# Dedicated load/store streams and a software-pipelined Vector-engine order for the first attention-score phase (att1)

A Trainium2 kernel in raw Bass, reviewed for correctness before it was run.

## The reference

~~~python
import numpy as np
import jax
import jax.numpy as jnp
def _softmax(x, axis=-1):
    return jax.nn.softmax(x, axis=axis)
def _gelu(x):
    return jax.nn.gelu(x, approximate=True)
def _silu(x):
    return jax.nn.silu(x)
def _sigmoid(x):
    return jax.nn.sigmoid(x)
def _layernorm(x, axis=-1, eps=1e-05):
    m = jnp.mean(x, axis=axis, keepdims=True)
    v = jnp.var(x, axis=axis, keepdims=True)
    return (x - m) / jnp.sqrt(v + eps)
def _scatter_add(tgt, idx, src, axis=0):
    return tgt.at[idx].add(src)
def _segment_sum(src, seg, n):
    return jax.ops.segment_sum(src, seg, n)
kernel_name = 'mk_gnn_preln_d4_gnn_r64_111ab1'
def setup_inputs(seed: int=0):
    np.random.seed(seed)
    _w = jnp.asarray
    def _rec_inputs():
        import jax
        import jax.numpy as jnp
        _gk = jax.random.key(seed)
        x = -0.000202 + 1 * jax.random.normal(jax.random.fold_in(_gk, 1), (100000, 64), jnp.float32)
        src = jax.random.randint(jax.random.fold_in(_gk, 2), (50000,), 0, 100000, jnp.int32)
        dst = jax.random.randint(jax.random.fold_in(_gk, 3), (50000,), 0, 100000, jnp.int32)
        _o = jnp.argsort(dst, stable=True)
        src = src[_o]
        dst = dst[_o]
        edge_type_16 = jax.random.randint(jax.random.fold_in(_gk, 13), (50000,), 0, 16, jnp.int32)
        return (x, src, dst, edge_type_16)
    x, src, dst, edge_type_16 = _rec_inputs()
    def _L0_gnn_setup():
        import jax, jax.numpy as jnp
        import numpy as np
        N_NODES = 100000
        N_EDGES = 15625
        D_IN = 64
        D_OUT = 64
        N_RELS = 16
        key = jax.random.key(seed)
        k1, k2, k3, k4, k5 = jax.random.split(key, 5)
        feat = jax.random.normal(k1, (N_NODES, D_IN), dtype=jnp.float32)
        weight = jax.random.normal(k2, (N_RELS, D_IN, D_OUT), dtype=jnp.float32) * 0.05
        src = jax.random.randint(k3, (N_EDGES,), 0, N_NODES)
        dst = jax.random.randint(k4, (N_EDGES,), 0, N_NODES)
        etypes = jax.random.randint(k5, (N_EDGES,), 0, N_RELS)
        return {'feat': feat, 'weight': weight, 'src': src, 'dst': dst, 'etypes': etypes}
    _L0_gnn_all = _L0_gnn_setup()
    _L0_gnn_in = {k: v for k, v in _L0_gnn_all.items() if k in ('weight',)}
    del _L0_gnn_all
    def _L1_gnn_setup():
        import jax, jax.numpy as jnp
        import numpy as np
        N_NODES = 100000
        N_EDGES = 25000
        D = 64
        N_LAYERS = 3
        def _sage_conv(x, src, dst, Wl, Wr, b, n_nodes):
            msgs = x[src]
            summed = jax.ops.segment_sum(msgs, dst, num_segments=n_nodes)
            cnt = jax.ops.segment_sum(jnp.ones(src.shape[0], x.dtype), dst, num_segments=n_nodes)
            agg = summed / jnp.maximum(cnt, 1.0)[:, None]
            return agg @ Wl + x @ Wr + b
        key = jax.random.key(seed)
        k1, k2, k3, k4 = jax.random.split(key, 4)
        x = jax.random.normal(k1, (N_NODES, D), dtype=jnp.float32)
        edge_index = jax.random.randint(k2, (2, N_EDGES), 0, N_NODES, dtype=jnp.int64)
        scale = 1.0 / np.sqrt(D)
        Wl = jax.random.normal(k3, (N_LAYERS, D, D), dtype=jnp.float32) * scale
        Wr = jax.random.normal(k4, (N_LAYERS, D, D), dtype=jnp.float32) * scale
        b = jnp.zeros((N_LAYERS, D), dtype=jnp.float32)
        return {'x': x, 'edge_index': edge_index, 'Wl': Wl, 'Wr': Wr, 'b': b}
    _L1_gnn_all = _L1_gnn_setup()
    _L1_gnn_in = {k: v for k, v in _L1_gnn_all.items() if k in ('Wl', 'Wr', 'b')}
    del _L1_gnn_all
    def _L2_gnn_setup():
        import jax, jax.numpy as jnp
        import numpy as np
        N_NODES = 100000
        N_EDGES = 25000
        D_IN = 64
        D_OUT = 64
        key = jax.random.key(seed)
        k1, k2, k3, k4, k5 = jax.random.split(key, 5)
        feat = jax.random.normal(k1, (N_NODES, D_IN), dtype=jnp.float32)
        weight1 = jax.random.normal(k2, (D_IN, D_OUT), dtype=jnp.float32) * (1.0 / np.sqrt(D_IN))
        weight2 = jax.random.normal(k3, (D_IN, D_OUT), dtype=jnp.float32) * (1.0 / np.sqrt(D_IN))
        src = jax.random.randint(k4, (N_EDGES,), 0, N_NODES, dtype=jnp.int32)
        dst = jax.random.randint(k5, (N_EDGES,), 0, N_NODES, dtype=jnp.int32)
        return {'feat': feat, 'weight1': weight1, 'weight2': weight2, 'src': src, 'dst': dst}
    _L2_gnn_all = _L2_gnn_setup()
    _L2_gnn_in = {k: v for k, v in _L2_gnn_all.items() if k in ('weight1', 'weight2')}
    del _L2_gnn_all
    def _L3_gnn_setup():
        import jax, jax.numpy as jnp
        import numpy as np
        N, E_RAND, F_IN = (50000, 12500, 64)
        H1, C1 = (4, 32)
        H2, C2 = (1, 64)
        NEG_SLOPE = 0.2
        def gatv2(x, edge_index, Wl, bl, Wr, br, att, bias, H, C, concat):
            n = x.shape[0]
            src, dst = (edge_index[0], edge_index[1])
            xl = (x @ Wl.T + bl).reshape(n, H, C)
            xr = (x @ Wr.T + br).reshape(n, H, C)
            s = jax.nn.leaky_relu(xl[src] + xr[dst], NEG_SLOPE)
            e = jnp.einsum('ehc,hc->eh', s, att)
            m = jax.ops.segment_max(e, dst, num_segments=n)
            p = jnp.exp(e - m[dst])
            z = jax.ops.segment_sum(p, dst, num_segments=n)
            alpha = p / (z[dst] + 1e-16)
            out = jax.ops.segment_sum(xl[src] * alpha[:, :, None], dst, num_segments=n)
            out = out.reshape(n, H * C) if concat else out.mean(axis=1)
            return out + bias
        key = jax.random.key(seed)
        ks = jax.random.split(key, 16)
        er = jax.random.randint(ks[0], (2, E_RAND), 0, N)
        sl = jnp.tile(jnp.arange(N, dtype=er.dtype)[None, :], (2, 1))
        edge_index = jnp.concatenate([er, sl], axis=1)
        x = jax.random.normal(ks[1], (N, F_IN), dtype=jnp.float32)
        def lin(k, fan_out, fan_in):
            s = 1.0 / np.sqrt(fan_in)
            return jax.random.normal(k, (fan_out, fan_in), dtype=jnp.float32) * s
        inp = {'x': x, 'edge_index': edge_index, 'Wl1': lin(ks[2], H1 * C1, F_IN), 'bl1': jnp.zeros((H1 * C1,), jnp.float32), 'Wr1': lin(ks[3], H1 * C1, F_IN), 'br1': jnp.zeros((H1 * C1,), jnp.float32), 'att1': jax.random.normal(ks[4], (H1, C1), dtype=jnp.float32) * (1.0 / np.sqrt(C1)), 'bias1': jnp.zeros((H1 * C1,), jnp.float32), 'Wl2': lin(ks[5], H2 * C2, H1 * C1), 'bl2': jnp.zeros((H2 * C2,), jnp.float32), 'Wr2': lin(ks[6], H2 * C2, H1 * C1), 'br2': jnp.zeros((H2 * C2,), jnp.float32), 'att2': jax.random.normal(ks[7], (H2, C2), dtype=jnp.float32) * (1.0 / np.sqrt(C2)), 'bias2': jnp.zeros((C2,), jnp.float32)}
        return inp
    _L3_gnn_all = _L3_gnn_setup()
    _L3_gnn_in = {k: v for k, v in _L3_gnn_all.items() if k in ('Wl1', 'bl1', 'Wr1', 'br1', 'att1', 'bias1', 'Wl2', 'bl2', 'Wr2', 'br2', 'att2', 'bias2')}
    del _L3_gnn_all
    return {'x': x, 'src': src, 'dst': dst, 'edge_type_16': edge_type_16, 'L0_gnn_weight': _L0_gnn_in['weight'], 'L1_gnn_Wl': _L1_gnn_in['Wl'], 'L1_gnn_Wr': _L1_gnn_in['Wr'], 'L1_gnn_b': _L1_gnn_in['b'], 'L2_gnn_weight1': _L2_gnn_in['weight1'], 'L2_gnn_weight2': _L2_gnn_in['weight2'], 'L3_gnn_Wl1': _L3_gnn_in['Wl1'], 'L3_gnn_bl1': _L3_gnn_in['bl1'], 'L3_gnn_Wr1': _L3_gnn_in['Wr1'], 'L3_gnn_br1': _L3_gnn_in['br1'], 'L3_gnn_att1': _L3_gnn_in['att1'], 'L3_gnn_bias1': _L3_gnn_in['bias1'], 'L3_gnn_Wl2': _L3_gnn_in['Wl2'], 'L3_gnn_bl2': _L3_gnn_in['bl2'], 'L3_gnn_Wr2': _L3_gnn_in['Wr2'], 'L3_gnn_br2': _L3_gnn_in['br2'], 'L3_gnn_att2': _L3_gnn_in['att2'], 'L3_gnn_bias2': _L3_gnn_in['bias2']}
def reference(x, src, dst, edge_type_16, L0_gnn_weight, L1_gnn_Wl, L1_gnn_Wr, L1_gnn_b, L2_gnn_weight1, L2_gnn_weight2, L3_gnn_Wl1, L3_gnn_bl1, L3_gnn_Wr1, L3_gnn_br1, L3_gnn_att1, L3_gnn_bias1, L3_gnn_Wl2, L3_gnn_bl2, L3_gnn_Wr2, L3_gnn_br2, L3_gnn_att2, L3_gnn_bias2):
    import jax
    import jax.numpy as jnp
    def _L0_gnn_ref(feat, weight, src, dst, etypes):
        import jax, jax.numpy as jnp
        import numpy as np
        N_NODES = 100000
        N_EDGES = 15625
        D_IN = 64
        D_OUT = 64
        N_RELS = 16
        h = feat[src]
        n_rels = weight.shape[0]
        e, d_out = (h.shape[0], weight.shape[2])
        def step(m, rw):
            r, w_r = rw
            mask = jnp.where(etypes == r, 1.0, 0.0).astype(h.dtype)
            m = m + mask[:, None] * (h @ w_r)
            return (m, None)
        m0 = jnp.zeros((e, d_out), dtype=h.dtype)
        m, _ = jax.lax.scan(step, m0, (jnp.arange(n_rels), weight))
        out = jax.ops.segment_sum(m, dst, num_segments=feat.shape[0])
        return out
    def _L1_gnn_ref(x, edge_index, Wl, Wr, b):
        import jax, jax.numpy as jnp
        import numpy as np
        N_NODES = 100000
        N_EDGES = 25000
        D = 64
        N_LAYERS = 3
        def _sage_conv(x, src, dst, Wl, Wr, b, n_nodes):
            msgs = x[src]
            summed = jax.ops.segment_sum(msgs, dst, num_segments=n_nodes)
            cnt = jax.ops.segment_sum(jnp.ones(src.shape[0], x.dtype), dst, num_segments=n_nodes)
            agg = summed / jnp.maximum(cnt, 1.0)[:, None]
            return agg @ Wl + x @ Wr + b
        src, dst = (edge_index[0], edge_index[1])
        n = x.shape[0]
        h = x
        for i in range(N_LAYERS - 1):
            h = _sage_conv(h, src, dst, Wl[i], Wr[i], b[i], n)
            h = jax.nn.relu(h)
        h = _sage_conv(h, src, dst, Wl[-1], Wr[-1], b[-1], n)
        return h
    def _L2_gnn_ref(feat, weight1, weight2, src, dst):
        import jax, jax.numpy as jnp
        import numpy as np
        N_NODES = 100000
        N_EDGES = 25000
        D_IN = 64
        D_OUT = 64
        N = feat.shape[0]
        ones_e = jnp.ones(src.shape[0], dtype=feat.dtype)
        out_deg = jnp.clip(jax.ops.segment_sum(ones_e, src, num_segments=N), 1.0)
        feat_n = feat * jax.lax.rsqrt(out_deg)[:, None]
        h_src = feat_n[src]
        copy_sum = jax.ops.segment_sum(h_src, dst, num_segments=N)
        inner_sum = jax.ops.segment_sum(h_src * feat_n[dst], dst, num_segments=N)
        rst = copy_sum @ weight1 + inner_sum @ weight2
        in_deg = jnp.clip(jax.ops.segment_sum(ones_e, dst, num_segments=N), 1.0)
        rst = rst * jax.lax.rsqrt(in_deg)[:, None]
        return rst
    def _L3_gnn_ref(x, edge_index, Wl1, bl1, Wr1, br1, att1, bias1, Wl2, bl2, Wr2, br2, att2, bias2):
        import jax, jax.numpy as jnp
        import numpy as np
        N, E_RAND, F_IN = (50000, 12500, 64)
        H1, C1 = (4, 32)
        H2, C2 = (1, 64)
        NEG_SLOPE = 0.2
        def gatv2(x, edge_index, Wl, bl, Wr, br, att, bias, H, C, concat):
            n = x.shape[0]
            src, dst = (edge_index[0], edge_index[1])
            xl = (x @ Wl.T + bl).reshape(n, H, C)
            xr = (x @ Wr.T + br).reshape(n, H, C)
            s = jax.nn.leaky_relu(xl[src] + xr[dst], NEG_SLOPE)
            e = jnp.einsum('ehc,hc->eh', s, att)
            m = jax.ops.segment_max(e, dst, num_segments=n)
            p = jnp.exp(e - m[dst])
            z = jax.ops.segment_sum(p, dst, num_segments=n)
            alpha = p / (z[dst] + 1e-16)
            out = jax.ops.segment_sum(xl[src] * alpha[:, :, None], dst, num_segments=n)
            out = out.reshape(n, H * C) if concat else out.mean(axis=1)
            return out + bias
        h = gatv2(x, edge_index, Wl1, bl1, Wr1, br1, att1, bias1, H1, C1, True)
        h = jax.nn.elu(h)
        out = gatv2(h, edge_index, Wl2, bl2, Wr2, br2, att2, bias2, H2, C2, False)
        return out
    edge_index = jnp.stack([src, dst])
    h = jnp.maximum(_layernorm(x, axis=-1), 0.0)
    x = x + _L0_gnn_ref(h, L0_gnn_weight, src, dst, edge_type_16)
    h = jnp.maximum(_layernorm(x, axis=-1), 0.0)
    x = x + _L1_gnn_ref(h, edge_index, L1_gnn_Wl, L1_gnn_Wr, L1_gnn_b)
    h = jnp.maximum(_layernorm(x, axis=-1), 0.0)
    x = x + _L2_gnn_ref(h, L2_gnn_weight1, L2_gnn_weight2, src, dst)
    h = jnp.maximum(_layernorm(x, axis=-1), 0.0)
    x = x + _L3_gnn_ref(h, edge_index, L3_gnn_Wl1, L3_gnn_bl1, L3_gnn_Wr1, L3_gnn_br1, L3_gnn_att1, L3_gnn_bias1, L3_gnn_Wl2, L3_gnn_bl2, L3_gnn_Wr2, L3_gnn_br2, L3_gnn_att2, L3_gnn_bias2)
    return x
_drawn_inputs = setup_inputs
def setup_inputs(seed=0):
    import zlib
    import numpy as np
    out = dict(_drawn_inputs(seed))
    spreads = {'L1_gnn_b': (0.0, 0.1),
     'L3_gnn_bl1': (0.0, 0.314),
     'L3_gnn_br1': (0.0, 0.8),
     'L3_gnn_bias1': (0.0, 0.1),
     'L3_gnn_bl2': (0.0, 0.1),
     'L3_gnn_br2': (0.0, 0.8),
     'L3_gnn_bias2': (0.0, 0.1)}
    factors = {'L3_gnn_Wr1': 8.0, 'L3_gnn_att1': 4.749, 'L3_gnn_Wr2': 8.0, 'L3_gnn_att2': 5.276}
    for name, (base, spread) in spreads.items():
        noise = np.random.default_rng([zlib.crc32(name.encode()), seed]).standard_normal(out[name].shape)
        drawn = base * np.exp(spread * noise) if base else spread * noise
        out[name] = jnp.asarray(drawn.astype(out[name].dtype))
    for name, factor in factors.items():
        out[name] = (out[name] * factor).astype(out[name].dtype)
    return out
~~~

## The kernel before

This version passed the check below.

Parts that the change does not touch are left out, as marked.

~~~python
from contextlib import ExitStack
import numpy as np
import concourse.bass as bass
from concourse import mybir
ALU = mybir.AluOpType
ACT = mybir.ActivationFunctionType
F32 = mybir.dt.float32
F16 = mybir.dt.float16
I32 = mybir.dt.int32
AX_X = mybir.AxisListType.X
P = 128
N = 100000
E = 50000
D = 64
D2 = 2 * D
C = 28
CHUNKS = 14
TURNS = CHUNKS // 2
TILES = C * CHUNKS
ROWS = P * TILES
G4 = 4
GROUPS = C // G4
PC = 14
PCHUNKS = TILES // PC
NP_ = 125
NT = N // NP_
NC = 20
NCHUNKS = NT // NC
NGROUPS = NC // G4
RELS = 16
HEADS = 4
HI = (N >> 8) + 1
LOB = 2
PAD = 131071
FAR = 131072.0
BIG = 1.0e30
EPS = 1.0e-5
WEIGHT_LOADS = 35
HSLOT = 3 * (HI + 1) + 2 * 256
HCOLS = 4
HTURNS = TILES // (2 * HCOLS)
(DF, DL, JP, JN, WH, PEN_P, PEN_N, CAP_P, CAP_N, FT_ROW, FT_HAS, FT_OUT, INV_FT, RSIN_FT, RSDST_FT,
 MISS, SCR, CNT_C) = range(18)
IX_FT, IX_FTG, IX_LASTQ, IX_LAST, IX_OUT, SCR_I, SCR_J, NEG = range(8)
# ... lines 45 to 56 left out
def build_program(nc, x, src, dst, etype, w0, wl, wr, wb, w1, w2, gwl1, gbl1, gwr1, gbr1, gatt1, gbias1,
                  gwl2, gbl2, gwr2, gbr2, gatt2, gbias2, out):
    with ExitStack() as ctx:
        def sb(name, shape, dt=F32):
            return ctx.enter_context(nc.sbuf_tensor(name, shape, dt))
        def dram(name, shape, dt=F32):
            return nc.dram_tensor(name, shape, dt, kind="Internal").ap()
# ... lines 64 to 89 left out
        EE = sb("EE", [P, 3 * HEADS, TILES])
        Ea, Eb, Ec = EE[:, 0:HEADS, :], EE[:, HEADS:2 * HEADS, :], EE[:, 2 * HEADS:, :]
        G = sb("G", [P, 2, C * D])
        XB = sb("XB", [P, 2, C * D])
        HH = sb("HH", [P, 2, C * D2])
        R = sb("R", [P, 2, C * D2])
        O = sb("O", [P, 2, C * D2])
        PG = sb("PG", [P, 2, PC * D])
        AT = sb("AT", [P, 2, 512])
        SX = sb("SX", [P, 2, 1024])
        XC = sb("XC", [P, C * D])
        SQ = sb("SQ", [P, C * D])
        IW = sb("IW", [P, 2, C], I32)
# ... lines 103 to 112 left out
        WD = sb("WD", [P, 3, D])
        WS = sb("WS", [P, 3, D2])
# ... lines 115 to 117 left out
        BS = sb("BS", [1, 3, D2])
        BG2 = sb("BG2", [1, D2])
        ATTD = sb("ATTD", [P, HEADS])
# ... lines 121 to 127 left out
        CARRY = sb("CARRY", [P, P])
# ... lines 129 to 132 left out
        VB = sb("VB", [P, D])
        PS = ctx.enter_context(nc.psum_tensor("PS", [P, 8, 512], F32))
        def sem(name):
            return ctx.enter_context(nc.semaphore(name))
# ... lines 137 to 144 left out
        XN = [HH[0:NP_, j // 2, j % 2 * C * D:j % 2 * C * D + NC * D] for j in range(4)]
        s_asked, s_moved = sem("sort_asked_of_pool"), sem("sort_rows_moved")
        s_move, s_place = sem("sort_dma_done"), [sem("records_placed0"), sem("records_placed1")]
        BITS = PAD.bit_length()
        SETUP_ASKS, PASS_ASKS = 3, 2
# ... lines 150 to 183 left out
        SM_STEPS = 17
# ... lines 185 to 195 left out
        SRC_UNITS, NODE_UNITS = lone_units(GROUPS, range(3)), lone_units(NGROUPS, [2])
        SRC_RING, NODE_RING = 2, 5
        CREDIT = 5
        PAIRS = C // 2
        SRC_AT = [O[:, k, C * D:C * D + 1024] for k in range(2)]
        NODE_AT = [SX[:, k, :] for k in range(2)]
        MASKED = [SX[:].rearrange("p b n -> p (b n)"), EE[:, 6:, :].rearrange("p k t -> p (k t)")[:, 0:2048]]
        TY = [tmp[:, b * C:(b + 1) * C] for b in range(2)]
# ... lines 204 to 212 left out
        LAYERS = [f"layer{k}" for k in range(4)]
# ... lines 214 to 223 left out
        BAR = {name: n for n, name in enumerate(["setup", "bins", "source", "dest", "nodes", "prep"])}
# ... lines 225 to 229 left out
        AHEAD = 2
        XL = [t.rearrange("p b n -> p (b n)") for t in (G[:], XB[:])]
        def chunk(t, c, width):
            return t[:, bass.ds(c * width, width)]
        def over(ap, n):
            return ap.unsqueeze(2).broadcast_to([ap.shape[0], ap.shape[1], n])
        def cut(ap, n=D):
            return ap.rearrange("p (m n) -> p m n", n=n)
        def paired(eng, turns, body, start=0):
            with eng.Fori(start, turns) as it:
                for b in range(2):
# ... lines 241 to 252 left out
        def _(sp):
            barrier = Barrier(sp)
            FULL = P - 1
            REST = E - FULL * TILES
# ... lines 257 to 290 left out
            def streams(phase, chunks, loads, stores, begin=None):
                def load(i, it, b):
                    if begin:
                        begin(i, it, b)
                    for to, of in loads(i, b):
                        sp.dma_start(to, of).then_inc(s_ld[b], 16)
                def store(i, it, b):
                    sp.wait_ge(s_done, before[phase, "done"] + 1 + i)
                    for to, of in stores(i, b):
                        sp.dma_start(to, of).then_inc(s_st[b], 16)
                    sp.wait_ge(s_st[b], before[phase, "st"] + 16 * len(stores(0, 0)) * (it + 1))
                for b in range(2):
                    load(b, 0, b)
# ... lines 304 to 314 left out
            CD = C * D
# ... lines 316 to 324 left out
            def load_nodes(i, j):
                sp.dma_start(XN[j], chunk(x_nodes, i, NC * D)).then_inc(s_xn[j], 16)
            def store_nodes(i, j, more=True):
                sp.wait_ge(s_done, before["nodes", "done"] + 1 + i)
                if more:
                    load_nodes(i + 4, j)
                sp.dma_start(chunk(out_nodes, i, NC * D), R[0:NP_, j % 2, 0:NC * D]).then_inc(s_st[j % 2], 16)
            for j in range(4):
                load_nodes(j, j)
# ... lines 334 to 338 left out
            for b in range(2):
                sp.wait_ge(s_st[b], before["nodes", "st"] + 16 * (NCHUNKS // 2))
            barrier()
            sp.wait_ge(s_prep, 4)
            sp.dma_start(lone_xl2, XC[:]).then_inc(s_lone, 16)
            sp.wait_ge(s_lone, 16)
            barrier()
            def layer_streams(phase, early, late, stores, early_free, finished, c_of=lambda i: i, totals=None):
                def load_early(i, it, b):
                    for to, of in early(c_of(i), b):
                        sp.dma_start(to, of).then_inc(s_ldg[b], 16)
                def load_late(i, it, b):
                    for to, of in late(c_of(i), b):
                        sp.dma_start(to, of).then_inc(s_ld[b], 16)
                def store(i, it, b):
                    finished(i, b)
                    for to, of in stores(c_of(i), b):
                        sp.dma_start(to, of).then_inc(s_st[b], 16)
                    sp.wait_ge(s_st[b], before[phase, "st"] + 16 * len(stores(0, 0)) * (it + 1))
                for b in range(2):
                    load_early(b, 0, b)
# ... lines 360 to 369 left out
                    load_late(i + 1, None, 1 - b)
                def store_totals(i, b):
                    if totals is not None:
                        sp.dma_start(chunk(totals, c_of(i), CD), R[:, b, 0:CD]).then_inc(s_tot[b], 16)
                if early_free:
                    early_free(0)
                    load_early(2, 1, 0)
                    store_totals(0, 0)
                    with sp.Fori(0, TURNS - 2) as it:
                        early_turn(2 * it + 1, 1, it)
                        early_turn(2 * it + 2, 0, it)
                    early_turn(CHUNKS - 3, 1, TURNS - 2)
                    store(CHUNKS - 3, TURNS - 2, 1)
                    load_late(CHUNKS - 1, TURNS - 1, 1)
                else:
                    paired(sp, TURNS - 1, turn)
                for b in range(2):
                    if totals is not None:
                        early_free(CHUNKS - 2 + b)
                        store_totals(CHUNKS - 2 + b, b)
                        sp.wait_ge(s_tot[b], before[phase, "tot"] + 16 * (TURNS + 1))
                    store(CHUNKS - 2 + b, TURNS - 1, b)
            def products_out(phase):
                def wait(i, b):
                    sp.wait_ge(s_out, before[phase, "group"] + AHEAD + GROUPS * (i + 1))
                return wait
            def chunk_done(phase):
                def wait(i, b):
                    sp.wait_ge(s_done, before[phase, "done"] + 1 + i)
                return wait
            def patched(phase, n):
                sp.wait_ge(s_patched, before[phase, "patched"] + 16 * n)
            for k, layer in enumerate(LAYERS):
                normed = k >= 2
                right = lambda b: cut(HH[:, b, :], D2)[:, :, D:]
                layer_streams(
                    layer, lambda c, b: [(G[:, b, :], chunk(lone[k], c, CD))],
                    lambda c, b: [(right(b), cut(chunk(table[k], c, CD)))] + [(XB[:, b, :], chunk(resid[k - 2], c, CD))] * normed,
                    lambda c, b: [(chunk(table[k + 1], c, CD), O[:, b, 0:CD])]
                    + [(chunk(resid[k - 1], c, CD), XB[:, b, :])] * normed,
                    lambda i: sp.wait_ge(s_scan, before[layer, "scan"] + 1 + i),
                    chunk_done(layer) if normed else products_out(layer), totals=total[k + 1])
                barrier()
                patched(layer, 1 + normed)
                barrier()
            layer_streams(
                "att1", lambda c, b: [(G[:, b, :], chunk(lone[3], c, CD))],
                lambda c, b: [(XB[:, b, :], chunk(table[4], c, CD))],
                lambda c, b: [(chunk(xl1, c, 2 * CD), O[:, b, :])],
                lambda i: sp.wait_ge(s_left, 1 + i),
                products_out("att1"), lambda i: (CHUNKS - 1) - i if isinstance(i, int) else i * (-1) + (CHUNKS - 1))
            barrier()
            barrier()
            def load_sums(i, b):
                sp.dma_start(XL[b], chunk(xl1, i, 2 * CD)).then_inc(s_ld[b], 16)
            def sums(i, it, b, more=True):
                sp.wait_ge(s_scan, before["sum1", "scan"] + 1 + i)
                sp.dma_start(chunk(total_g1, i, 2 * CD), R[:, b, :]).then_inc(s_st[b], 16)
                sp.wait_ge(s_st[b], before["sum1", "st"] + 16 * (it + 1))
                if more:
                    load_sums(i + 2, b)
                products_out("sum1")(i, b)
                sp.dma_start(chunk(table_l2, i, CD), O[:, b, 0:CD]).then_inc(s_rows[b], 16)
                sp.dma_start(chunk(table_r2, i, CD), O[:, b, CD:]).then_inc(s_rows[b], 16)
            for b in range(2):
                load_sums(b, b)
            paired(sp, TURNS - 1, sums)
            for b in range(2):
                sums(CHUNKS - 2 + b, TURNS - 1, b, more=False)
                sp.wait_ge(s_rows[b], 32 * (TURNS + 1))
            barrier()
            patched("sum1", 2)
            barrier()
            layer_streams(
                "att2", lambda c, b: [(G[:, b, :], lone_xl2)],
                lambda c, b: [(XB[:, b, :], chunk(table_r2, c, CD))],
                lambda c, b: [(chunk(xl2, c, CD), G[:, b, :])],
                None, chunk_done("att2"), lambda i: (CHUNKS - 1) - i if isinstance(i, int) else i * (-1) + (CHUNKS - 1))
            barrier()
            barrier()
            def scattered(i, b):
                sp.wait_ge(s_ready, before["sum2", "ready"] + 1 + i)
                sp.wait_ge(s_sc[b], 16 * C * ((i - b) // 2 + 1) if isinstance(i, int) else (i - b) * (8 * C) + 16 * C)
            layer_streams(
                "sum2", lambda c, b: [], lambda c, b: [(G[:, b, :], chunk(xl2, c, CD)), (XB[:, b, :], chunk(resid[2], c, CD))],
                lambda c, b: [(chunk(total_g2, c, CD), R[:, b, 0:CD])], None, scattered)
            barrier()
            patched("sum2", 1)
            barrier()
        @block.gpsimd
        def _(pool):
            step = Chain(pool, chp)
            pool.memset(dsti[:], PAD).then_inc(s_fill, 1)
            pool.memset(srci[:], PAD).then_inc(s_fill, 1)
            pool.memset(tmp[:].bitcast(I32), 0).then_inc(s_fill, 1)
            pool.memset(colsi[:], -1).then_inc(s_fill, 1)
# ... lines 466 to 476 left out
            def gather(to, table_, idx, bound, signal):
                return pool.indirect_dma_start(to, None, table_, bass.IndirectOffsetOnAxis(ap=idx, axis=0),
                                               bounds_check=bound, oob_is_err=False).then_inc(signal, 16)
            moved = 0
            def move(to, of):
# ... lines 482 to 496 left out
            with pool.If(disorder > 0):
# ... lines 498 to 502 left out
                with pool.Fori(0, BITS) as bit:
# ... lines 504 to 518 left out
                    with pool.Fori(0, TURNS) as it:
                        for b in range(2):
# ... lines 521 to 524 left out
                            for j in range(C):
                                pool.indirect_dma_start(sort_rows, bass.IndirectOffsetOnAxis(ap=w_place[:, j:j + 1], axis=0),
                                                        w_record[:, 4 * j:4 * j + 4], None, bounds_check=ROWS - 1,
                                                        oob_is_err=False).then_inc(s_place[b], 16)
                            pool.wait_ge(s_place[b], bit * (TURNS * 16 * C) + it * (16 * C) + 16 * C)
                            settle()
# ... lines 531 to 536 left out
            for which, (idx, to) in enumerate(((srci, xsrc), (dsti, xdst))):
                def turn(it, b, first):
# ... lines 539 to 545 left out
                    pool.wait_ge(chp, 1)
                    pool.dma_start(chunk(to, 2 * it + b, PC * D), PG[:, b, :]).then_inc(s_pst[b], 16)
                if which == 0:
                    for b in range(2):
# ... lines 550 to 571 left out
            def gathers(phase, table_, to):
                def turn(i, it, b):
                    step.reset()
                    pool.wait_ge(s_ldg[b], before[phase, "ldg"] + 16 * (it + 1))
                    c = i if phase in LAYERS else i * (-1) + (CHUNKS - 1)
                    step(pool.tensor_copy(IW[:, b, :], srcq[:, bass.ds(c * C, C)]))
# ... lines 578 to 580 left out
            def scatter(of, table_, idx, bound, signal):
                return pool.indirect_dma_start(table_, bass.IndirectOffsetOnAxis(ap=idx, axis=0), of, None,
                                               bounds_check=bound, oob_is_err=False).then_inc(signal, 16)
            at_tail, to_tail, last_tail = colsi[:, IX_FTG:IX_FTG + 1], colsi[:, IX_FT:IX_FT + 1], colsi[:, IX_LAST:IX_LAST + 1]
            for k, layer in enumerate(LAYERS):
# ... lines 586 to 611 left out
            def output(i, it, b):
                step.reset()
                pool.wait_ge(s_ready, before["sum2", "ready"] + 1 + i)
                step(pool.tensor_copy(IW[:, b, :], dstq[:, bass.ds(i * C, C)]))
                for j in range(C):
# ... lines 617 to 625 left out
        def _(dve):
# ... lines 627 to 816 left out
            def norm(x_in, h_out, n, ln, parts=P):
# ... lines 818 to 826 left out
                return dve.scalar_tensor_tensor(out=cut(h_out), in0=xc, scalar=0.0, in1=over(inv, D), op0=ALU.max, op1=ALU.mult)
            def scans(out_, in_, flags, initial, width, n=C, backward=False):
                order = slice(None, None, -1) if backward else slice(None)
                for f in range(width) if isinstance(width, int) else width:
# ... lines 831 to 833 left out
            CD = C * D
# ... lines 835 to 837 left out
            def source_first(i, it, b):
                dve.wait_ge(s_ld[b], before["source", "ld"] + 16 * (it + 1))
                step(cast(TY[b], etf[:, bass.ds(i * C, C)]))
                ln = before["source", "ln"] + (1 if isinstance(i, int) and i == 0 else 2 * i)
                norm(XB[:, b, :], G[:, b, :], C, ln).then_inc(s_ready, 1)
                dve.wait_ge(s_ready, before["source", "ready"] + 1 + i)
                step(dve.memset(col(SCR), 0.0))
            def source(i, it, b, next_it=None):
# ... lines 846 to 853 left out
                if next_it is not None:
                    source_first(i + 1, next_it, 1 - b)
                dve.wait_ge(s_lput, before["source", "lone"] + CREDIT + len(SRC_UNITS) * (i + 1))
                step(tt(XB[:, b, :], XB[:, b, :], O[:, b, 0:CD], ALU.add))
                ln = before["source", "ln"] + (2 * i + 3 if next_it is not None else 2 * i + 2)
# ... lines 859 to 873 left out
            def dest(i, it, b):
                step.reset()
                dve.wait_ge(s_ld[b], before["dest", "ld"] + 32 * (it + 1))
                step(tt(cut(SQ[:]), VB[:].unsqueeze(1).broadcast_to([P, C, D]), over(first_tail[:, bass.ds(i * C, C)], D), ALU.mult))
                step(tt(XB[:, b, :], XB[:, b, :], R[:, b, 0:CD], ALU.add))
                step(tt(XB[:, b, :], XB[:, b, :], SQ[:], ALU.add))
                norm(XB[:, b, :], G[:, b, :], C, before["dest", "ln"] + 1 + i).then_inc(s_done, 1)
                wait_done("dest", i)
            paired(dve, TURNS, dest)
            barrier()
            def nodes_first(i, turn, j):
                dve.wait_ge(s_xn[j], 16 * (turn + 1))
                step(dve.memset(col(SCR), 0.0))
                norm(XN[j], G[0:NP_, j % 2, 0:NC * D], NC, before["nodes", "ln"] + 1 + i, NP_).then_inc(s_ready, 1)
            def nodes_last(i, half, j):
                dve.wait_ge(s_st[j % 2], before["nodes", "st"] + 16 * half)
                step(dve.memset(col(SCR), 0.0))
                dve.wait_ge(s_lput, before["nodes", "lone"] + CREDIT + len(NODE_UNITS) * (i + 1))
                tt(R[0:NP_, j % 2, 0:NC * D], XN[j], O[0:NP_, j % 2, 0:NC * D], ALU.add).then_inc(s_done, 1)
                wait_done("nodes", i)
# ... lines 894 to 917 left out
            step(ts(cols[:, SCR:SCR + 1], PG[:, 0, 0:1], 1.0, 0.0, ALU.subtract, ALU.max))
            cast(coli(IX_LAST), cols[:, SCR:SCR + 1]).then_inc(s_last, 1)
            dve.wait_ge(s_prep, 2)
            step(dve.reciprocal(rs_src[:], rs_src[:]))
# ... lines 922 to 925 left out
            step(ts(col(SCR), col(SCR), 1.0, -1.0, ALU.min, ALU.add))
            tt(col(SCR), col(SCR), bias1c[:], ALU.max).then_inc(s_prep, 1)
            dve.wait_ge(s_carry, before["prep", "carry"] + 1)
            step(cast(cut(XC[:]), PS[:, 3, 0:D].unsqueeze(1).broadcast_to([P, C, D])))
# ... lines 930 to 953 left out
            for k, layer in enumerate(LAYERS):
# ... lines 955 to 963 left out
                def state(i, it, b):
                    dve.wait_ge(s_scan, before[layer, "scan"] + 1 + i)
                    step(dve.memset(col(SCR), 0.0))
                    dve.wait_ge(s_ld[b], before[layer, "ld"] + (1 + normed) * 16 * (it + 1))
                    operands(k, i, b, C).then_inc(s_ready, 1)
                def finish(i, it, b):
                    dve.wait_ge(s_out, before[layer, "group"] + AHEAD + GROUPS * (i + 1))
                    new_state(k, layer, i, b, C)
                if normed:
                    gathered(0, 0, 0)
                    state(0, 0, 0)
                    def turn(i, it, b, next_it):
                        gathered(i + 1, next_it, 1 - b)
                        finish(i, it, b)
                        state(i + 1, next_it, 1 - b)
                    with dve.Fori(0, TURNS - 1) as it:
                        turn(2 * it, it, 0, it)
                        turn(2 * it + 1, it, 1, it + 1)
                    turn(CHUNKS - 2, TURNS - 1, 0, TURNS - 1)
                    finish(CHUNKS - 1, TURNS - 1, 1)
                else:
                    def turn(i, it, b):
                        gathered(i, it, b)
                        state(i, it, b)
                    paired(dve, TURNS, turn)
                step.reset()
                barrier()
                dve.wait_ge(s_patch, before[layer, "patch"] + 16 * (2 + normed))
                dve.wait_ge(s_carry, before[layer, "carry"] + 1)
                step(tt(R[:, 0, 0:D], R[:, 0, 0:D], PS[:, 3, 0:D], ALU.add))
                operands(k, CHUNKS, 0, 1).then_inc(s_ready, 1)
                if normed:
                    dve.wait_ge(s_out, before[layer, "group"] + AHEAD + GROUPS * CHUNKS + 1)
# ... lines 997 to 1006 left out
                cast(tz[:, 1, 0:heads], Z[:, 0:heads, 0]).then_inc(s_sm, 1)
                dve.wait_ge(s_sm, at + 2)
                row = lambda k: rowz[0:heads, k, :]
                step(cast(rowz[0:heads, 4:6, :].rearrange("h k p -> h (k p)"), PS[0:heads, 0, 0:2 * P]))
                step(dve.tensor_tensor_scan(out=row(6), data0=row(0), data1=row(4), initial=-BIG, op0=ALU.add, op1=ALU.max))
                step(dve.tensor_tensor_scan(out=row(7)[:, ::-1], data0=row(1)[:, ::-1], data1=row(5)[:, ::-1], initial=-BIG, op0=ALU.add, op1=ALU.max))
                step(dve.memset(rowz[0:heads, 4:6, :], -BIG))
                step(tt(row(4)[:, 1:], row(6)[:, 0:P - 1], row(2)[:, 1:], ALU.add))
                tt(row(5)[:, 0:P - 1], row(7)[:, 1:], row(3)[:, 0:P - 1], ALU.add).then_inc(s_sm, 1)
                dve.wait_ge(s_sm, at + 4)
                step(cast(tz[:, 2:4, 0:heads], PS[:, 1, 0:2 * HEADS].rearrange("p (k h) -> p k h", k=2)[:, :, 0:heads]))
                step(tt(Y[:, 0:heads, :], Y[:, 0:heads, :], Z[:, 0:heads, :], ALU.max))
                for seg, k in ((first_seg, 2), (last_seg, 3)):
                    step(ts(pen, seg[:], BIG, -BIG, ALU.mult, ALU.add))
                    for h in range(heads):
                        step(dve.scalar_tensor_tensor(out=Y[:, h, :], in0=pen, scalar=tz[:, k, h:h + 1], in1=Y[:, h, :], op0=ALU.add, op1=ALU.max))
                tt(X[:, 0:heads, :], X[:, 0:heads, :], Y[:, 0:heads, :], ALU.subtract).then_inc(s_sm, 1)
                dve.wait_ge(s_sm, at + 6)
                for h in range(heads):
                    step(dve.tensor_tensor_scan(out=Z[:, h, :], data0=same[:], data1=X[:, h, :], initial=0.0, op0=ALU.mult, op1=ALU.add))
                cast(tz[:, 4, 0:heads], Z[:, 0:heads, TILES - 1]).then_inc(s_sm, 1)
                dve.wait_ge(s_sm, at + 8)
                step(cast(tz[:, 6, 0:heads], PS[:, 2, 0:heads]))
                for h in range(heads):
                    step(dve.scalar_tensor_tensor(out=Z[:, h, :], in0=first_seg[:], scalar=tz[:, 6, h:h + 1], in1=Z[:, h, :], op0=ALU.mult, op1=ALU.add))
                step(ts(Z[:, 0:heads, :], Z[:, 0:heads, :], 1e-16, None, ALU.add))
                step(dve.reciprocal(Z[:, 0:heads, :], Z[:, 0:heads, :]))
                step(tt(Y[:, 0:heads, :], Z[:, 0:heads, :], first_tail[:].unsqueeze(1).broadcast_to([P, heads, TILES]), ALU.mult))
                step(dve.tensor_reduce(tz[:, 5, 0:heads], Y[:, 0:heads, :], AX_X, ALU.add))
            def back(i):
                return i * (-1) + (CHUNKS - 1)
            dve.wait_ge(s_patch, before["att1", "patch"] + 16)
            step(cast(HH[:, 1, D:D2], VB[:]))
            def spread(phase, i, it, b, to, initial):
                dve.wait_ge(s_ld[b], before[phase, "ld"] + 16 * (it + 1))
                at = bass.ds(back(i) * C, C)
                step(tt(cut(XB[:, b, :]), cut(XB[:, b, :]), over(tail[:, at], D), ALU.mult))
                step(cast(st[:, 0, :], rest[:, at]))
                return scans(to, cut(XB[:, b, :]), st[:, 0, :], initial, D, backward=True)
            def operands1(i, it, b):
                step.reset()
                spread("att1", i, it, b, halves(b, C)[1], HH[:, 1 - b, D:D2]).then_inc(s_ready, 1)
                dve.wait_ge(s_ready, before["att1", "ready"] + 1 + i)
                step(dve.memset(col(SCR), 0.0))
            def scores1(i, it, b):
                for g in range(GROUPS):
                    k = (g + b * GROUPS) % 2
                    at = before["att1", "group"] + GROUPS * i + g
                    dve.wait_ge(s_sums, GROUPS * i + g + 1)
                    dve.scalar_tensor_tensor(out=SX[:, k, 0:512], in0=SX[:, k, 0:512], scalar=0.2, in1=SX[:, k, 0:512],
                                             op0=ALU.mult, op1=ALU.max).then_inc(s_leaky, 1)
                    dve.wait_ge(s_mult, at + 1 + AHEAD)
                    tt(cut(O[:, b, g * 512:(g + 1) * 512], D2), cut(PS[:, 6 + k, :], D2), bl1b[:].unsqueeze(1).broadcast_to([P, G4, D2]),
                       ALU.add).then_inc(s_out, 1)
                dve.wait_ge(s_scored, GROUPS * i + GROUPS)
                step(cast(Ea[:, :, bass.ds(back(i) * C, C)].rearrange("p h j -> p j h"), cut(PS[:, 2 + b, 0:C * HEADS], HEADS)))
            def both1(i, it, b):
                operands1(i, it, b)
                scores1(i, it, b)
            paired(dve, TURNS, both1)
            step.reset()
            barrier()
            softmax(HEADS, Ea, Eb, Ec, 0)
            barrier()
            def weighted(i, it, b, between=None):
                step.reset()
                dve.wait_ge(s_ld[b], before["sum1", "ld"] + 16 * (it + 1))
                at = bass.ds(i * C, C)
                rows4 = lambda t: t.rearrange("p (j h c) -> p j h c", h=HEADS, c=D2 // HEADS)
                per_head = lambda e: e[:, :, at].rearrange("p h j -> p j h").unsqueeze(3).broadcast_to([P, C, HEADS, D2 // HEADS])
                step(tt(rows4(XL[b]), rows4(XL[b]), per_head(Ea), ALU.mult))
                for g in range(GROUPS):
                    fs = range(g * D2 // GROUPS, (g + 1) * D2 // GROUPS)
                    last = scans(cut(R[:, b, :], D2), cut(XL[b], D2), same[:, at], R[:, 1 - b, 2 * CD - D2:], fs)
                    if g == GROUPS - 1:
                        last.then_inc(s_scan, 1)
                    if between:
                        between(g)
                dve.wait_ge(s_scan, before["sum1", "scan"] + 1 + i)
                tt(rows4(HH[:, b, :]), rows4(R[:, b, :]), per_head(Ec), ALU.mult).then_inc(s_ready, 1)
            def elu(i, b, g, n=G4):
                k = (g + b * GROUPS) % 2
                at = GROUPS * i + g
                dve.wait_ge(s_exp, at + 1)
                step(ts(SX[:, k, 0:n * P], SX[:, k, 0:n * P], 1.0, -1.0, ALU.min, ALU.add))
                dve.wait_ge(s_mult, before["sum1", "group"] + GROUPS * i + g + 1)
                dve.scalar_tensor_tensor(out=AT[:, k, 0:n * P], in0=PS[:, 4 + k, 0:n * P], scalar=bias1c[:], in1=SX[:, k, 0:n * P],
                                         op0=ALU.add, op1=ALU.max).then_inc(s_elu, 1)
            def elus(i, b):
                return lambda g: elu(i, b, g)
            dve.sem_inc(s_elu, AHEAD)
            weighted(0, 0, 0)
            with dve.Fori(0, TURNS - 1) as it:
                weighted(2 * it + 1, it, 1, elus(2 * it, 0))
                weighted(2 * it + 2, it + 1, 0, elus(2 * it + 1, 1))
            weighted(CHUNKS - 1, TURNS - 1, 1, elus(CHUNKS - 2, 0))
            for g in range(GROUPS):
                elu(CHUNKS - 1, 1, g)
            step.reset()
            barrier()
            dve.wait_ge(s_patch, before["sum1", "patch"] + 16)
            dve.wait_ge(s_carry, before["sum1", "carry"] + 1)
            step(tt(R[:, 0, 0:D2], R[:, 0, 0:D2], PS[:, 3, 0:D2], ALU.add))
            tt(cut(HH[:, 0, 0:D2], D2 // HEADS), cut(R[:, 0, 0:D2], D2 // HEADS), over(tz[:, 5, :], D2 // HEADS), ALU.mult).then_inc(s_ready, 1)
            elu(CHUNKS, 0, 0, 1)
            barrier()
            dve.wait_ge(s_patch, before["att2", "patch"] + 16)
            step(cast(HH[:, 1, 0:D], VB[:]))
            def scores2(i, it, b):
# ... lines 1116 to 1118 left out
                dve.wait_ge(s_g[b], before["att2", "gath"] + 16 * C * (it + 1))
                step(dve.memset(col(SCR), 0.0))
                dve.wait_ge(s_scan2, i + 1)
                step(tt(two, G[:, b, :], one, ALU.add))
                step(dve.scalar_tensor_tensor(out=two, in0=two, scalar=0.2, in1=two, op0=ALU.mult, op1=ALU.max))
                step(tt(cut(two), cut(two), attb2[:].unsqueeze(1).broadcast_to([P, C, D]), ALU.mult))
                dve.tensor_reduce(Eb[:, 0, bass.ds(back(i) * C, C)], cut(two), AX_X, ALU.add).then_inc(s_done, 1)
            paired(dve, TURNS, scores2)
            step.reset()
            barrier()
# ... lines 1129 to 1134 left out
            def weighted2(i, it, b):
                step.reset()
                dve.wait_ge(s_ld[b], before["sum2", "ld"] + 32 * (it + 1))
                at = bass.ds(i * C, C)
                step(tt(cut(G[:, b, :]), cut(G[:, b, :]), over(Eb[:, 0, at], D), ALU.mult))
                scans(cut(R[:, b, 0:CD]), cut(G[:, b, :]), same[:, at], R[:, 1 - b, CD - D:CD], D).then_inc(s_scan, 1)
                dve.wait_ge(s_scan, before["sum2", "scan"] + 1 + i)
                result(R[:, b, 0:CD], O[:, b, 0:CD], XB[:, b, :], C, over(Ec[:, 0, at], D)).then_inc(s_ready, 1)
            paired(dve, TURNS, weighted2)
            step.reset()
# ... lines 1145 to 1147 left out
            step(tt(R[:, 0, 0:D], R[:, 0, 0:D], PS[:, 3, 0:D], ALU.add))
            result(R[:, 0, 0:D], O[:, 0, 0:D], XB[:, 0, 0:D], 1, over(tz[:, 5, 0:1], D)).then_inc(s_sm, 1)
            barrier()
        @block.tensor
        def _(pe):
# ... lines 1153 to 1188 left out
            def lone_unit(phase, units, ring, first_bank, arrays, parts, i, b, n):
# ... lines 1190 to 1195 left out
                if stage == "turn":
                    pe.wait_ge(s_ready, before[phase, "ready"] + 1 + i)
                    for q in range(2):
                        last = pe.transpose(PS[:, bank, q * parts:(q + 1) * parts],
# ... lines 1200 to 1212 left out
            def spread(i, b, q):
                pe.wait_ge(s_ready, before["source", "ready"] + 1 + i)
                pe.wait_ge(s_mask, i * PAIRS + q + 1)
                for j in range(2):
# ... lines 1217 to 1254 left out
            pe.matmul(PS[:, 3, 0:D], cols[:, SCR:SCR + 1].broadcast_to([P, P]), WG2[:, 0:D], start=True, stop=False)
            pe.matmul(PS[:, 3, 0:D], ones[:], BG2[:, 0:D], start=False, stop=True).then_inc(s_carry, 1)
            barrier()
            def turn(phase, i, b, g, n=G4, freed=None):
                pe.wait_ge(s_ready, before[phase, "ready"] + 1 + i)
                if 2 <= g < GROUPS:
                    pe.wait_ge(*(freed(i, g - 2) if freed else (s_copied, before[phase, "group"] + GROUPS * i + g - 1)))
                k = (g + b * GROUPS) % 2
                for q in range(n):
                    last = pe.transpose(PS[:, 4 + k, q * P:(q + 1) * P], HH[:, b, (g * G4 + q) * D2:(g * G4 + q + 1) * D2], ident[:])
                last.then_inc(s_turned, 1)
            def multiply(phase, i, b, g, weights, bias, width, n=G4, to_bank=None, ready=None):
                k = (g + b * GROUPS) % 2
                at = before[phase, "group"] + GROUPS * i + g
                if ready is None:
                    pe.wait_ge(s_copied, before[phase, "group"] + GROUPS * i + g + 1)
                else:
                    pe.wait_ge(*ready(i, g))
                pe.wait_ge(s_out, at + 1)
                for q in range(n):
# ... lines 1275 to 1281 left out
                last.then_inc(s_mult, 1)
            def products(phase, *how, **more):
                def body(i, it, b):
                    for g in range(GROUPS + 2):
# ... lines 1286 to 1310 left out
            def scored1(i, b, g):
# ... lines 1312 to 1317 left out
                last.then_inc(s_scored, 1)
            def scores1(i, it, b):
                pe.wait_ge(s_left, 1 + i)
                for g in range(GROUPS + 3):
                    if g < GROUPS:
# ... lines 1323 to 1357 left out
        def _(act):
# ... lines 1359 to 1366 left out
            def root(n, ln, parts=P):
                act.wait_ge(s_var, ln)
                act.activation(st[0:parts, 2, 0:n], st[0:parts, 1, 0:n], ACT.Sqrt, bias=epsc[0:parts, :], scale=1.0 / D).then_inc(s_std, 1)
            def norm(n, ln):
                square(n, ln)
                root(n, ln)
            def lone_unit(phase, units, ring, first_bank, arrays, parts, rows_to, i, b, n, last_bias=2):
# ... lines 1374 to 1376 left out
                at = arrays[(g + b * (len(units) % 2)) % 2]
                act.wait_ge(s_lmade, before[phase, "lone"] + len(units) * i + n + 1)
                if stage == "turn":
                    last = act.copy(at[:, 0:width], PS[:, bank, 0:width])
# ... lines 1381 to 1396 left out
            EARLY, LATER = 8, 12
            def units(i, b, some):
                rows_to = lambda k: (HH[:, b, 0:C * D], HH[:, b, C * D:], O[:, b, 0:C * D])[k]
                for n in some:
                    lone_unit("source", SRC_UNITS, SRC_RING, 6, SRC_AT, P, rows_to, i, b, n)
            def source(i, it, b, more=True):
                units(i, b, range(LATER, len(SRC_UNITS)))
                for q in range(PAIRS):
# ... lines 1405 to 1427 left out
            barrier()
            def nodes(i, it, b, more=True):
                ln = before["nodes", "ln"] + 2 + i
                for n in range(len(NODE_UNITS)):
# ... lines 1432 to 1445 left out
            act.wait_ge(s_last, 1)
            act.activation(cols[:, SCR:SCR + 1], bias1c[:], ACT.Exp).then_inc(s_prep, 1)
            barrier()
            def copy(phase, i, b, g, n=G4):
# ... lines 1450 to 1488 left out
            put_scores = products("att1", copy, score_sums)
            def scores1(i, it, b):
                act.wait_ge(s_g[b], before["att1", "gath"] + 16 * C * (it + 1))
                act.copy(cut(HH[:, b, :], D2)[:, :, 0:D], cut(G[:, b, :])).then_inc(s_left, 1)
                put_scores(i, it, b)
            paired(act, TURNS, scores1)
# ... lines 1495 to 1531 left out
_INS = ['x', 'src', 'dst', 'edge_type_16', 'L0_gnn_weight', 'L1_gnn_Wl', 'L1_gnn_Wr', 'L1_gnn_b',
# ... lines 1533 to 1535 left out
def kernel(**inputs):
# ... lines 1537 to 1540 left out
    for name in _INS:
        a = np.ascontiguousarray(inputs[name])
        arrays[f"in_{name}"] = a
        args.append(nc.dram_tensor(f"in_{name}", a.shape, mybir.dt.from_np(a.dtype), kind="ExternalInput").ap())
    out = nc.dram_tensor("out_nodes", (N, D), F32, kind="ExternalOutput").ap()
# ... lines 1546 to 1548 left out
~~~

## The change

The att1 phase stops using the shared `layer_streams` helper and gets its own SP loop. Each input buffer is refilled as soon as its reader is done, and the store of `O` no longer holds back the next load. On the Vector engine, `operands1` for chunk i+1 runs before `scores1` for chunk i, so the backward scan overlaps the transposes and matmuls of the chunk before it. The guard on reuse of `O` moves from an SP wait to a wait on `s_st[b]` inside `scores1`.

~~~diff
--- before.py
+++ after.py
@@ -411,14 +411,27 @@
                     chunk_done(layer) if normed else products_out(layer), totals=total[k + 1])
                 barrier()
                 patched(layer, 1 + normed)
                 barrier()
-            layer_streams(
-                "att1", lambda c, b: [(G[:, b, :], chunk(lone[3], c, CD))],
-                lambda c, b: [(XB[:, b, :], chunk(table[4], c, CD))],
-                lambda c, b: [(chunk(xl1, c, 2 * CD), O[:, b, :])],
-                lambda i: sp.wait_ge(s_left, 1 + i),
-                products_out("att1"), lambda i: (CHUNKS - 1) - i if isinstance(i, int) else i * (-1) + (CHUNKS - 1))
+            def att1_states(i, b):
+                sp.dma_start(XB[:, b, :], chunk(table[4], i * (-1) + (CHUNKS - 1), CD)).then_inc(s_ld[b], 16)
+            def att1_defaults(i, b):
+                sp.dma_start(G[:, b, :], chunk(lone[3], i * (-1) + (CHUNKS - 1), CD)).then_inc(s_ldg[b], 16)
+            def att1_turn(i, it, b, more=True):
+                if more:
+                    sp.wait_ge(s_ready, before["att1", "ready"] + 1 + i)
+                    att1_states(i + 2, b)
+                    sp.wait_ge(s_left, 1 + i)
+                    att1_defaults(i + 2, b)
+                products_out("att1")(i, b)
+                sp.dma_start(chunk(xl1, i * (-1) + (CHUNKS - 1), 2 * CD), O[:, b, :]).then_inc(s_st[b], 16)
+            for b in range(2):
+                att1_states(b, b)
+                att1_defaults(b, b)
+            paired(sp, TURNS - 1, att1_turn)
+            for b in range(2):
+                att1_turn(CHUNKS - 2 + b, None, b, more=False)
+                sp.wait_ge(s_st[b], before["att1", "st"] + 16 * TURNS)
             barrier()
             barrier()
             def load_sums(i, b):
                 sp.dma_start(XL[b], chunk(xl1, i, 2 * CD)).then_inc(s_ld[b], 16)
@@ -1048,8 +1061,10 @@
                 spread("att1", i, it, b, halves(b, C)[1], HH[:, 1 - b, D:D2]).then_inc(s_ready, 1)
                 dve.wait_ge(s_ready, before["att1", "ready"] + 1 + i)
                 step(dve.memset(col(SCR), 0.0))
             def scores1(i, it, b):
+                dve.wait_ge(s_st[b], before["att1", "st"] + 16 * it)
+                step(dve.memset(col(SCR), 0.0))
                 for g in range(GROUPS):
                     k = (g + b * GROUPS) % 2
                     at = before["att1", "group"] + GROUPS * i + g
                     dve.wait_ge(s_sums, GROUPS * i + g + 1)
@@ -1059,12 +1074,17 @@
                     tt(cut(O[:, b, g * 512:(g + 1) * 512], D2), cut(PS[:, 6 + k, :], D2), bl1b[:].unsqueeze(1).broadcast_to([P, G4, D2]),
                        ALU.add).then_inc(s_out, 1)
                 dve.wait_ge(s_scored, GROUPS * i + GROUPS)
                 step(cast(Ea[:, :, bass.ds(back(i) * C, C)].rearrange("p h j -> p j h"), cut(PS[:, 2 + b, 0:C * HEADS], HEADS)))
-            def both1(i, it, b):
-                operands1(i, it, b)
-                scores1(i, it, b)
-            paired(dve, TURNS, both1)
+            operands1(0, 0, 0)
+            with dve.Fori(0, TURNS - 1) as it:
+                operands1(2 * it + 1, it, 1)
+                scores1(2 * it, it, 0)
+                operands1(2 * it + 2, it + 1, 0)
+                scores1(2 * it + 1, it, 1)
+            operands1(CHUNKS - 1, TURNS - 1, 1)
+            scores1(CHUNKS - 2, TURNS - 1, 0)
+            scores1(CHUNKS - 1, TURNS - 1, 1)
             step.reset()
             barrier()
             softmax(HEADS, Ea, Eb, Ec, 0)
             barrier()
~~~

## The check

The check is the build for the chip, then a run in the instruction-level simulator with its race detector on. The run must end, and the outputs must be finite and agree with the reference within bounds. The ways it can end:

A. it passes
B. a data race: two accesses to the same memory (SBUF, PSUM or DRAM) that nothing orders, a PSUM bank conflict among them
C. a semaphore race: a wait that different increments can meet, or an increment or clear that is not ordered with a wait and can change what the wait sees
D. deadlock or hang: instructions wait on each other for ever, whether the build finds the cycle, the simulator stops, or the run times out
E. NaN or inf turns up in an output or on the way
F. wrong values: finite, but they differ from the reference by more than the check allows
G. a read of memory that was never written or still holds another tile's data, or an access out of bounds
H. the build refuses the kernel: no space, an operand or instruction that the hardware rules do not allow, or a check of the builder such as low-precision accumulation
I. the chip stops the program with an error

## The review, before the run

Sizes: CHUNKS = 14, TURNS = 7, GROUPS = 7. The new Vector order is ops(0); then for it = 0..5: ops(2it+1), sc(2it), ops(2it+2), sc(2it+1); then ops(13), sc(12), sc(13). Every chunk appears once in each role. ops(i+1) always follows sc(i-1).

**O[b] against its store.** The old order was implicit: SP waited for the store before issuing the late load that `operands1` needed. The new guard is `dve.wait_ge(s_st[b], before["att1", "st"] + 16 * it)`. Chunk 2it+b needs the store of chunk 2it+b-2, which is the it-th on that semaphore, so 16*it is exact. At it = 0 the value is already reached. sc(12) and sc(13) wait for 96, and six stores per side have been issued by then. The memset after the wait gives it an instruction of its own.

**Two stores on one semaphore.** SP no longer waits after each store. The Trainium skill's "DMA: Bandwidth & Descriptors" warns that two DMAs in flight on one semaphore can satisfy each other's waits. Store i+2 needs `s_out` from sc(i+2), which itself waited for store i on the same `s_st[b]`. Only one store per side is in flight.

**XB[b].** The refill for i+2 follows `s_ready` ≥ base+1+i. That increment sits on the last scan of ops(i), which is the last reader. `s_ld[b]` gets 16 per chunk, 112 in total, as before.

**G[b].** The refill follows `s_left` ≥ 1+i, after ACT's copy, which itself waited for the gathers. Those gathers have then also finished reading `IW[b]`. `s_ldg` still counts 112 per side.

**HH (least trust).** ops(i+1) now writes the right halves of HH[1-b] before sc(i). The previous readers on another engine are PE's transposes of chunk i-1. sc(i-1) waited `s_scored` ≥ GROUPS*(i-1)+GROUPS, and that increment comes after those transposes in PE order. The initial value HH[:, b, D:D2] comes from ops(i), which waits on its own `s_ready` before going on. ACT's left halves are disjoint columns.

**What `s_ready` used to imply.** It once also meant that sc(i-1) had finished; now it means only sc(i-2). Consumers that could have leaned on this:
- PS[2+b]: the cast of chunk i-2 precedes ops(i). PE's score matmuls also wait for the leaky step of sc(i). While DVE casts chunk i-1, the other score bank is in use.
- PS[6+k]: PE still waits on `s_out`, two groups ahead, and DVE on `s_mult`.
- PS[4+k], AT and SX at a chunk boundary: PE's `for g in range(GROUPS + 3)` drains one chunk, its scores included, before the next chunk's transposes. PE order covers groups 0 and 1. The sums' banks and ACT's guard on SX are not shown. The visible waits leave banks 0 and 1 for the sums, and PE order protects SX without DVE.

**Deadlock.** ops(i+1) needs XB(i+1), loaded in SP turn i-1. SP gets there after `s_out` of chunk i-2, and sc(i-2) is already done. sc(i) needs store i-2, whose three SP waits are all met by sc(i-2). `operands1` waits on neither PE nor ACT, so no cycle closes.

**Loops and indices.** SP's loop covers turns 0..11 and loads chunks up to 13; turns 12 and 13 only store. Both sides then wait for 112 on `s_st` before the barrier. The reversed index runs 13..0 with no out-of-range slice, and the loop and integer forms agree. ops(2it+2) passes it+1, so its load wait is 16*(it+2), which is right.

**Chain.** Each `operands1` begins with `step.reset()`, and the step before it is of the same kind as in the old loop. The sum1 phase already mixes a peeled first call with a loop in this way.

**Numerics, shapes, build.** Operations, dtypes, scan order and tile sizes are unchanged, and there is no new allocation.

Chances: A 88%, B 5%, C 2%, D 2%, E 0.5%, F 1%, G 0.5%, H 0.5%, I 0.5%.

Forecast: A

## The result

The version passed the check.

## Which parts matter

Each of these was run through the same check:

- the change without its part at lines 415 to 420 (from `layer_streams(`) of the kernel before: passed the check
- the change without its part at lines 1052 to 1052 (from `for g in range(GROUPS):`) of the kernel before: failed with a data race ("RaceCondition: Single-core race (core 0) / WRITE(O) without proper synchronization with prior op READ(O) that updates stored1 to 1872, but this WRITE only waited on stored1 >= 1856. The prior op is SDMA packets on HWDGE queue of SP (qSPDynamicHW) engines 0,1,2,3,4,5,6,7,8,9,10,11,12,13,14,15 (#587 on engine 0). / Prior Instruction I-870 :  SP DMACopy out=[dt.float32@xl1_of_src_set:R[SP_tmp_868][[50176, 128], [1, 3584]], R64[SP_bcreg1_lo:SP_bcreg1_hi]] in=[dt.float32@O_set+3584:[[7168, 128], [1, 3584]], R64[SP_bcreg1_lo:SP_bcreg1_hi]] queue=qSPDynamicHW m")
- the change without its part at lines 1063 to 1066 (from `def both1(i, it, b):`) of the kernel before: passed the check

## Why

Two things changed together: how SP paces the transfers, and the order in which the Vector engine takes the chunks. The runs with a part left out separate them.

**`O` and its store.** In the kernel before, `store` in `layer_streams` ends with `sp.wait_ge(s_st[b], ...)`. In the lines shown, `load_late` for a later chunk on that side comes after it, and `operands1` waits for that load. So the Vector engine could not rewrite `O[b]` while its store was reading.

The new `att1_turn` issues the store and moves on. It refills `XB[b]` and `G[b]` for chunk i+2 before the store of chunk i, so the finished load of chunk i+2 says nothing about that store. The replacement is `dve.wait_ge(s_st[b], before["att1", "st"] + 16 * it)`. Chunk 2·it+b needs the store of chunk 2·it+b−2, which is store number it on that side, so the count is exact. The last calls use it = 6 and wait for 96, which is six stores.

The run without the lines inserted there failed with a data race. It reports a write to `O` against a store reading `O_set+3584`. As C·2·D = 28·128 = 3584, that is the b = 1 half. The store raises `stored1` to 1872, and the write had waited only for 1856: one store short. By the same arithmetic, `16 * (it - 1)` would be one store short from it = 1 on; that is not run.

The second inserted line, the memset after the wait, was left out together with the wait. Whether it is needed alone is not run.

**One semaphore per side.** Store i+2 is issued only after `products_out("att1")(i, b)` for chunk i+2. `scores1` for that chunk has by then waited for store i, so stores on one side cannot fill each other's counts. SP's final wait of 16·7 = 112 closes the phase.

**`XB[b]` and `G[b]`.** The refill of `XB[b]` follows `s_ready`, raised by the last scan of `operands1`, its last reader. The refill of `G[b]` follows `s_left`, raised by the ACT copy out of `G`. With the `s_ready` wait one chunk short, turn 0's refill would be unordered with the scan. From turn 1 on, SP has already waited in the turn before for `s_out` of chunk i−1, which `scores1` raises after `operands1` for chunk i. That variant is not run.

**`HH` under the new order.** `operands1` for chunk i+1 writes the right halves last used by chunk i−1. It comes after `scores1` for chunk i−1, which waits for `s_scored` up to GROUPS·i. By PE order, that chunk's transposes are finished. Moving `operands1` one chunk earlier again would lose this; that is not run.

**No deadlock.** `operands1` for chunk i+1 needs the load issued in SP turn i−1. SP reaches that turn after `s_out` for chunk i−2, raised by a `scores1` already behind in Vector order. `scores1` for chunk i waits for a store whose three SP waits are met by then.

**The SP loop and the Vector order do not need each other.** With the guard kept and the old `layer_streams` call kept beside the new Vector order, the check passed. With the guard and the old `both1` order kept beside the new SP loop, it also passed. Of the three parts tried, only the `s_st` guard was indispensable.

**Not settled.** No run isolates the `s_ready` or `s_left` waits, the `HH` order or the PSUM banks. Several lines of PE and ACT are left out, so the argument there rests on visible waits and the pass. No timing is shown, so any gain in speed is open.

## On a chip

The pass leaves open how the store of `O`, the early loads and the Vector writes overlap in real time. The Trainium skill's "DMA: Bandwidth & Descriptors" says only the full increment means that all data landed, and warns of two DMAs sharing one semaphore. The code keeps one `att1` store per side in flight and waits for whole multiples of 16, so it fits that rule, but no chip run is shown.

## The review in hindsight

The forecast was right. The deciding step was the count for `O[b]`: chunk 2it+b needs "the it-th" store on its semaphore, "so 16*it is exact". The run without that guard failed with the data race this reasoning implies, one store short.

The review also closed the shared-semaphore question, by showing that store i+2 cannot be issued before `scores1` for chunk i+2 has waited for store i. Its deadlock trace is consistent with the three passing runs, two of which mix old and new halves of the change.

It named `HH` as the place of least trust. No run isolates that place. The place shown to be breakable was `O`, which the review had put first and worked out in full.

## What to carry to other kernels

When a store's completion wait leaves the transfer engine so that loads can run ahead, look for what that wait protected besides the load. Here it also kept `O` from being rewritten, and that protection had to be put back: here the guard stands at the writer, with the store count of that trip. Then check that no wait can be met by the increments of a later transfer on the same semaphore, since two in flight can satisfy each other's counts. When the consumer's order changes too, test each half with the other half old: here both mixtures passed with the guard kept, and leaving out the guard did not.
